# A change to a kernel

A Trainium2 kernel in Tile for eight cores. Each change is traced through the code before it is run; then its result is given, and at the end why.

## The inputs

From the reference program:

~~~python
kernel_name = 'mk_adaln_d1_jaxref_r4_555c22'
~~~

The reference program's inputs, by name, type and shape, before any split over the cores:

~~~text
L0_attn_x: bfloat16 [4, 512, 512]
L0_attn_Wq: bfloat16 [512, 2048]
L0_attn_bq: bfloat16 [2048]
L0_attn_Wk: bfloat16 [512, 2048]
L0_attn_bk: bfloat16 [2048]
L0_attn_Wv: bfloat16 [512, 2048]
L0_attn_bv: bfloat16 [2048]
L0_attn_Wo: bfloat16 [2048, 512]
L0_attn_bo: bfloat16 [512]
L0_ffn_gate_weight: bfloat16 [8, 512]
L0_ffn_w_gate: bfloat16 [8, 352, 512]
L0_ffn_w_up: bfloat16 [8, 352, 512]
L0_ffn_w_down: bfloat16 [8, 512, 352]
L0_ffn_sw_gate: bfloat16 [704, 512]
L0_ffn_sw_up: bfloat16 [704, 512]
L0_ffn_sw_down: bfloat16 [512, 704]
L0_c: bfloat16 [4, 512]
L0_wmod: bfloat16 [512, 3072]
~~~

## The kernel

This version passes the check below.

~~~python
from contextlib import ExitStack
import concourse.bass as bass
from concourse import mybir
from concourse.libnrt import PhysicalAddress, get_dma_mask_from_physical, logical_to_physical_core_id
BF = mybir.dt.bfloat16
F32 = mybir.dt.float32
I32 = mybir.dt.int32
ACT = mybir.ActivationFunctionType
ALU = mybir.AluOpType
AX = mybir.AxisListType
PSUM = bass.MemoryType.PSUM
ALL = [list(range(8))]
MESH = ("core_a", "core_b", "hbm")
P = 128
def phys_of(arm, rank):
    lg = arm.logical - arm.logical % 8 + rank
    return logical_to_physical_core_id(lg, arm.node_id_4, trn_type="TRN2")
def route(arm, rank):
    phys = phys_of(arm, rank)
    pa = PhysicalAddress.from_phys(phys, node_id=arm.node_id_4)
    return dict(pid=pa.pnc, routing_id=pa.rid, dma_engine_mask=get_dma_mask_from_physical(arm.pa.phys, phys))
def engines(arm, src, dst):
    return bin(get_dma_mask_from_physical(phys_of(arm, src), phys_of(arm, dst))).count("1")
def input_shard_spec():
    return {
        "L0_attn_x": (("core_a", "core_b"), None, None),
        "L0_c": (("core_a", "core_b"), None),
        "L0_attn_Wq": (None, "hbm"),
        "L0_attn_bq": ("hbm",),
        "L0_attn_Wk": (None, "hbm"),
        "L0_attn_bk": ("hbm",),
        "L0_attn_Wv": (None, "hbm"),
        "L0_attn_bv": ("hbm",),
        "L0_ffn_w_gate": (MESH, None, None),
        "L0_ffn_w_up": (MESH, None, None),
        "L0_ffn_w_down": (MESH, None, None),
        "L0_ffn_sw_gate": (MESH, None),
        "L0_ffn_sw_up": (MESH, None),
        "L0_ffn_sw_down": (None, MESH),
    }
def kernel(tc, ins, outs):
    nc = tc.nc
    out = outs[0]
    x_d = ins["L0_attn_x"]
    wq_d, wk_d, wv_d, wo_d = (ins["L0_attn_" + k] for k in ("Wq", "Wk", "Wv", "Wo"))
    bq_d, bk_d, bv_d, bo_d = (ins["L0_attn_" + k] for k in ("bq", "bk", "bv", "bo"))
    gw_d = ins["L0_ffn_gate_weight"]
    wmod_d, c_d = ins["L0_wmod"], ins["L0_c"]
    pid_s = nc.sync.partition_id()
    pid_v = nc.vector.partition_id()
    pid_g = nc.gpsimd.partition_id()
    SC = 1.0 / (128.0 ** 0.5)
    with ExitStack() as top:
        top.enter_context(tc.manual_schedule())
        pool = lambda name, bufs=1, **k: top.enter_context(tc.tile_pool(name=name, bufs=bufs, **k))
        per = pool("per")
        dram = pool("drm", space=bass.MemoryType.DRAM)
        w8 = pool("w8")
        xpool = pool("x2p")
        bab = pool("bab")
        px_ = pool("pexp", bufs=3)
        sp = pool("small", bufs=8)
        dp = pool("diag", bufs=2)
        pA = pool("pA", bufs=3, space=PSUM)
        pT = pool("pT", bufs=2, space=PSUM)
        pO = pool("pO", bufs=2, space=PSUM)
        pY = pool("pY", bufs=1, space=PSUM)
        gu = [[per.tile([P, 8, 2, 440], BF, name="gu%d%d" % (a, z)) for z in range(2)] for a in range(2)]
        wd = per.tile([P, 8, 3, 512], BF, name="wd")
        wdr = dram.tile([8, 56, 512], BF, name="wdr")
        grow = dram.tile([1, 512], F32, name="grow")
        cwr = dram.tile([1, 1024], BF, name="cwr")
        recd = dram.tile([4, 512, 512], BF, name="recd")
        wdc = per.tile([112, 4, 512], BF, name="wdc")
        ident = per.tile([P, P], BF, name="ident")
        maskb = per.tile([P, 512], BF, name="maskb")
        gab = per.tile([P, 512], F32, name="gab")
        gbb = per.tile([P, 512], F32, name="gbb")
        modc = per.tile([P, 16], F32, name="modc")
        col, sg = (per.tile([P, 4], F32, name=nm) for nm in ("col", "sg"))
        hl = per.tile([P, 2, 4], BF, name="hl")
        gwT = per.tile([P, 4, 8], BF, name="gwT")
        sc2 = per.tile([P, 4, 2], BF, name="sc2")
        mh = per.tile([P, 1], F32, name="mh")
        kT = per.tile([P, 8, 512], BF, name="kT")
        vv = per.tile([P, 4, 1024], BF, name="vv")
        kTp = per.tile([P, 8, 512], BF, name="kTp")
        vvp = per.tile([P, 4, 1024], BF, name="vvp")
        qT = per.tile([P, 16, 32, 8], BF, name="qT")
        oT = per.tile([P, 16, 256], BF, name="oT")
        xp = per.tile([P, 2, 512], BF, name="xp")
        one1 = per.tile([1, P], BF, name="one1")
        cxs = ExitStack()
        late = []
        def flush():
            while late:
                late.pop(0)()
        class Unit:
            def __init__(self, pr, u):
                self.pr, self.u = pr, u
                self.kk, self.vv = (kT, vv) if pr < 4 else (kTp, vvp)
                self.ib = 1 if u else 0
                self.heads = (2 * pr, 2 * pr + 1) if u == 0 else (2 * pr + u - 1,)
                self.nz = len(self.heads)
                self.w = 512 if u else 256
            def logits(self):
                w = self.w
                self.s = s = pA.tile([P, 512], F32, name="s", tag="a")
                for z, h in enumerate(self.heads):
                    nc.tensor.matmul(s[:, z * w:(z + 1) * w], lhsT=qT[:, h, self.ib * 16:(self.ib + 1) * 16, :].rearrange("p a b -> p (a b)"),
                                     rhs=self.kk[:, h % 8, 0:w], start=True, stop=True)
            def rowmax(self):
                self.nm = sp.tile([P, 2], F32, name="nm", tag="nm")
                w = self.w
                for z in range(self.nz):
                    x = self.s[:, z * w:(z + 1) * w]
                    nc.vector.tensor_tensor_reduce(out=x, in0=x, in1=maskb[:, 512 - w:512], scale=-1.0, scalar=3e38, op0=ALU.add, op1=ALU.min,
                                                   accum_out=self.nm[:, z:z + 1])
            def exps(self):
                self.sm = sp.tile([P, 2], F32, name="sm", tag="sm")
                self.p = px_.tile([P, 512], BF, name="p", tag="p")
                w = self.w
                for z in range(self.nz):
                    nc.scalar.activation(self.p[:, z * w:(z + 1) * w], self.s[:, z * w:(z + 1) * w], ACT.Exp, scale=-1.0, bias=self.nm[:, z:z + 1], accum_out=self.sm[:, z:z + 1])
            def recip(self):
                self.rs = sp.tile([P, 2], F32, name="rs", tag="rs")
                nc.vector.reciprocal(self.rs[:, 0:self.nz], self.sm[:, 0:self.nz])
            def diag(self):
                self.dg = dp.tile([P, 2, P], BF, name="dg", tag="dg")
                for z in range(self.nz):
                    nc.vector.tensor_scalar(out=self.dg[:, z, :], in0=ident[:], scalar1=self.rs[:, z:z + 1], scalar2=None, op0=ALU.mult)
            def turn(self):
                self.t = pT.tile([P, 512], F32, name="t", tag="t")
                self.blocks, at = [], 0
                for q in range(4):
                    f = 64 if (q + 1) * P % self.w == 0 else 0
                    nc.tensor.matmul(self.t[:, at:at + P - f], lhsT=self.p[:, q * P:(q + 1) * P], rhs=self.dg[:, q * P // self.w, f:P], start=True, stop=True)
                    self.blocks.append((f, at, at + P - f))
                    at += P - f
            def turned(self, copy):
                self.ts = px_.tile([P, 448], BF, name="ts", tag="ts")
                n = self.blocks[-1][2]
                copy(self.ts[:, 0:n], self.t[:, 0:n])
            def values(self):
                nsb = self.w // P
                if self.u < 2:
                    Unit.o = pO.tile([P, 2, P], F32, name="o", tag="o")
                for z, h in enumerate(self.heads):
                    for sb in range(nsb):
                        f, a0, a1 = self.blocks[z * nsb + sb]
                        nc.tensor.matmul(Unit.o[:, h % 2, f:P], lhsT=self.vv[:, sb, (h % 8) * P:(h % 8 + 1) * P], rhs=self.ts[:, a0:a1],
                                         start=(sb == 0), stop=(sb == nsb - 1))
            def valued(self):
                if self.u != 1:
                    nc.scalar.copy(oT[:, 2 * self.pr:2 * self.pr + 2, self.ib * P:(self.ib + 1) * P], Unit.o[:])
        with ExitStack() as ph1:
            ppool = lambda name, bufs=1, **k: ph1.enter_context(tc.tile_pool(name=name, bufs=bufs, **k))
            b4 = ppool("b4")
            e = ppool("early")
            cT = e.tile([P, 4], BF, name="cT")
            with nc.allow_non_contiguous_dma(reason="small"):
                nc.scalar.dma_start(out=cT[:], in_=c_d[0].rearrange("(n p) -> p n", p=P))
                bkc = e.tile([P, 8], BF, name="bkc")
                bqc = e.tile([P, 8], BF, name="bqc")
            xs = bab.tile([P, 4, 512], BF, name="xs", tag="bA")
            xv = x_d[0].rearrange("(n p) d -> p n d", p=P)
            for z in ((0, 1), (1, 2), (2, 4)):
                nc.sync.dma_start(out=xs[:, z[0]:z[1], :], in_=xv[:, z[0]:z[1], :])
            wmv = wmod_d.rearrange("(n p) f -> p n f", p=P)
            def load_wm(g, tag):
                w = (bab if tag == "bB" else b4).tile([P, 4, 512], BF, name="wm%d" % g, tag=tag)
                nc.sync.dma_start(out=w[:], in_=wmv[:, :, g * 512:(g + 1) * 512])
                return w
            wm0 = load_wm(0, "bB")
            wm1 = load_wm(1, "bC")
            wk = w8.tile([P, 4, 1024], BF, name="wk", tag="wA")
            wv = w8.tile([P, 4, 1024], BF, name="wv", tag="wB")
            wq = w8.tile([P, 4, 1024], BF, name="wq", tag="wC")
            wkv = wk_d.rearrange("(n p) f -> p n f", p=P)
            nc.sync.dma_start(out=wk[:, :, 0:256], in_=wkv[:, :, 0:256])
            nc.sync.dma_start(out=wk[:, :, 256:1024], in_=wkv[:, :, 256:1024])
            with nc.allow_non_contiguous_dma(reason="small"):
                nc.sync.dma_start(out=bkc[:], in_=bk_d.rearrange("(n p) -> p n", p=P))
            nc.sync.dma_start(out=wq[:], in_=wq_d.rearrange("(n p) f -> p n f", p=P))
            nc.sync.dma_start(out=wv[:], in_=wv_d.rearrange("(n p) f -> p n f", p=P))
            nc.gpsimd.memset(ident[:], 0.0)
            nc.gpsimd.affine_select(out=ident[:], in_=ident[:], compare_op=ALU.not_equal, fill=1.0, base=0,
                                    pattern=[[-1, P]], channel_multiplier=1)
            nc.gpsimd.memset(mh[:], -0.5)
            nc.gpsimd.memset(maskb[:, 0:256], 0.0)
            nc.gpsimd.memset(one1[:], 1.0)
            it = e.tile([P, 1], I32, name="it")
            it2 = e.tile([P, 1], I32, name="it2")
            nc.gpsimd.iota(it[:], pattern=[[0, 1]], base=0, channel_multiplier=1)
            si = e.tile([P, 256], BF, name="si")
            nc.gpsimd.iota(si[:], pattern=[[1, 256]], base=0, channel_multiplier=0, allow_small_or_imprecise_dtypes=True)
            zero = qT[:, 0:2].rearrange("p a b c -> p (a b c)")
            nc.vector.memset(zero, 0.0)
            heat = pY.tile([P, 512], F32, name="heat", tag="y")
            def warm(n):
                for _ in range(n):
                    nc.tensor.matmul(heat[:], lhsT=zero[:, 0:P], rhs=zero, start=True, stop=True)
            warm(10)
            cf = e.tile([P, 4], F32, name="cf")
            ce = e.tile([P, 4], F32, name="ce")
            stats = e.tile([P, 4, 6], F32, name="stats")
            mv = e.tile([P, 4, 2], F32, name="mv")
            rstd = e.tile([P, 4], F32, name="rstd")
            xn = b4.tile([P, 4, 512], BF, name="xn", tag="bD")
            hT = e.tile([P, 4, 512], BF, name="hT")
            def mod_parts(w, pool, tag):
                ps = pool.tile([P, 4, 2], F32, name="pmc", tag=tag)
                for m in range(4):
                    for k in range(4):
                        nc.tensor.matmul(ps[:, m, :], lhsT=w[:, k, m * P:(m + 1) * P], rhs=sc2[:, k, :], start=(k == 0), stop=(k == 3))
                return ps
            def mod_cols(w, slot, plus1):
                ps = mod_parts(w, pO, "o")
                dst = modc[:, slot * 4:slot * 4 + 4]
                def evac():
                    nc.vector.tensor_reduce(out=dst, in_=ps[:], axis=AX.X, op=ALU.add)
                    if plus1:
                        nc.vector.tensor_scalar(out=dst, in0=dst, scalar1=plus1, scalar2=None, op0=ALU.add)
                return evac
            def mod_rows(w, dst, half, pool, tag, row=None):
                ps = mod_parts(w, pool, tag)
                def signs():
                    nc.vector.tensor_reduce(out=col[:], in_=ps[:], axis=AX.X, op=ALU.add)
                    nc.vector.tensor_scalar(out=sg[:], in0=col[:], scalar1=0.0, scalar2=0.5, op0=ALU.is_ge, op1=ALU.subtract)
                    nc.vector.scalar_tensor_tensor(out=col[:], in0=col[:], scalar=2.0, in1=sg[:], op0=ALU.mult, op1=ALU.mult)
                late.append(signs)
                yield
                flush()
                nc.gpsimd.tensor_scalar(out=col[:], in0=col[:], scalar1=0.25, scalar2=2.0 * half, op0=ALU.max, op1=ALU.mult)
                nc.gpsimd.tensor_tensor(out=col[:], in0=col[:], in1=sg[:], op=ALU.mult)
                if row is not None:
                    with nc.allow_non_contiguous_dma(reason="small"):
                        nc.sync.dma_start(out=row[0].rearrange("(m p) -> p m", p=P), in_=col[:])
                    nc.sync.dma_start(out=dst[:], in_=row[:].to_broadcast([P, 512]))
                    return
                nc.gpsimd.tensor_copy(hl[:, 0, :], col[:])
                nc.gpsimd.tensor_tensor(out=hl[:, 1, :], in0=col[:], in1=hl[:, 0, :], op=ALU.subtract)
                yield
                yield
                yield
                bc = pool.tile([P, 512], F32, name="bc", tag=tag)
                for m in range(4):
                    for q in range(2):
                        nc.tensor.matmul(bc[:, m * P:(m + 1) * P], lhsT=hl[:, q, m:m + 1].to_broadcast([P, P]), rhs=ident[:], start=(q == 0), stop=(q == 1))
                late.append(lambda: nc.scalar.copy(dst[:], bc[:]))
                yield
            if True:
                nc.scalar.activation(ce[:], cT[:], ACT.Tanh, scale=0.5)
                nc.gpsimd.tensor_scalar(out=ce[:], in0=ce[:], scalar1=0.5, scalar2=0.5, op0=ALU.mult, op1=ALU.add)
                nc.gpsimd.tensor_tensor(out=cf[:], in0=ce[:], in1=cT[:], op=ALU.mult)
                nc.gpsimd.tensor_copy(sc2[:, :, 0], cf[:])
                nc.gpsimd.tensor_tensor(out=sc2[:, :, 1], in0=cf[:], in1=sc2[:, :, 0], op=ALU.subtract)
                for z in range(2):
                    for n in (2 * z, 2 * z + 1):
                        nc.vector.bn_stats(out=stats[:, n, :], in_=xs[:, n, :])
                    for n in (2 * z, 2 * z + 1):
                        nc.vector.bn_aggr(out=mv[:, n, :], in_=stats[:, n, :])
                    zz = slice(2 * z, 2 * z + 2)
                    nc.vector.tensor_scalar(out=rstd[:, zz], in0=mv[:, zz, 1], scalar1=1e-5, scalar2=None, op0=ALU.add)
                    nc.gpsimd.tensor_tensor(out=rstd[:, zz], in0=rstd[:, zz], in1=mh[:].to_broadcast([P, 2]), op=ALU.pow)
                warm(6)
                ev = [mod_cols(wm0, 0, 0.0)]
                warm(2)
                ev.append(mod_cols(wm1, 1, 1.0))
                for n in range(4):
                    nc.vector.tensor_scalar(out=xn[:, n, :], in0=xs[:, n, :], scalar1=mv[:, n, 0:1], scalar2=rstd[:, n:n + 1],
                                            op0=ALU.subtract, op1=ALU.mult)
                    if n > 1:
                        ev[n - 2]()
                for hc in range(4):
                    tp = (pT if hc < 2 else pA).tile([P, 512], BF, name="tp", tag="t" if hc < 2 else "a")
                    for n in range(4):
                        nc.tensor.transpose(tp[:, n * P:(n + 1) * P], xn[:, n, hc * P:(hc + 1) * P], ident[:])
                    if hc % 2 == 0:
                        nc.vector.tensor_scalar(out=hT[:, hc, :], in0=tp[:], scalar1=modc[:, 4 + hc:5 + hc], scalar2=modc[:, hc:hc + 1],
                                                op0=ALU.mult, op1=ALU.add)
                    else:
                        nc.scalar.activation(hT[:, hc, :], tp[:], ACT.Identity, bias=modc[:, hc:hc + 1], scale=modc[:, 4 + hc:5 + hc])
                nc.vector.tensor_scalar(out=it2[:], in0=it[:], scalar1=3, scalar2=3, op0=ALU.arith_shift_right, op1=ALU.logical_shift_left)
                tf = e.tile([P, 2], F32, name="tf")
                nc.vector.tensor_tensor(out=it2[:], in0=it2[:], in1=it[:], op=ALU.add)
                nc.vector.tensor_copy(tf[:, 0:1], it2[:])
                nc.vector.tensor_scalar(out=tf[:, 1:2], in0=tf[:, 0:1], scalar1=8.0, scalar2=None, op0=ALU.add)
                tj = e.tile([P, 1], F32, name="tj")
                nc.vector.tensor_copy(tj[:], tf[:, bass.ds(pid_v % 2, 1)])
                nc.vector.tensor_scalar(out=maskb[:, 256:512], in0=si[:], scalar1=tj[:], scalar2=-1e30, op0=ALU.is_gt, op1=ALU.mult)
                with nc.allow_non_contiguous_dma(reason="small"):
                    nc.gpsimd.dma_start(out=bqc[:], in_=bq_d.rearrange("(n p) -> p n", p=P))
                bvb = e.tile([P, 1024], BF, name="bvb")
                nc.gpsimd.dma_start(out=bvb[:], in_=bv_d.rearrange("(o f) -> o f", o=1).to_broadcast([P, 1024]))
                bkf = e.tile([P, 8], F32, name="bkf")
                bqf = e.tile([P, 8], F32, name="bqf")
                bqs = e.tile([P, 8], F32, name="bqs")
                nc.vector.tensor_copy(bkf[:], bkc[:])
                nc.vector.tensor_copy(bqf[:], bqc[:])
                nc.vector.tensor_scalar(out=bqs[:], in0=bqc[:], scalar1=SC, scalar2=None, op0=ALU.mult)
            hTr = e.tile([P, 2, 4, 256], BF, name="hTr")
            jg = pid_g % 2
            nc.gpsimd.tensor_copy(hTr[:, 0], hT[:, :, bass.ds(jg * 256, 256)])
            nc.gpsimd.tensor_copy(hTr[:, 1], hT[:, :, bass.ds(256 - jg * 256, 256)])
            raws = []
            for a in range(2):
                wr, ws = ins["L0_ffn_" + ("w_gate", "w_up")[a]], ins["L0_ffn_" + ("sw_gate", "sw_up")[a]]
                raw = bab.tile([P, 4, 512], BF, name="raw%d" % a, tag="b" + "AB"[a])
                raws.append(raw)
                nc.sync.dma_start(out=raw[:, 0:2, :], in_=wr[0, 0:256].rearrange("(n p) h -> p n h", p=P))
                nc.sync.dma_start(out=raw[0:96, 2, :], in_=wr[0, 256:352])
                nc.sync.dma_start(out=raw[96:128, 2, :], in_=ws[0:32])
                nc.sync.dma_start(out=raw[0:56, 3, :], in_=ws[32:88])
            rawd = b4.tile([P, 4, 512], BF, name="rawd", tag="bC")
            nc.sync.dma_start(out=rawd[:, :, 0:352], in_=ins["L0_ffn_w_down"][0].rearrange("(n p) f -> p n f", p=P))
            nc.sync.dma_start(out=rawd[:, :, 352:440], in_=ins["L0_ffn_sw_down"].rearrange("(n p) f -> p n f", p=P))
            gwr = e.tile([8, 512], BF, name="gwr")
            nc.gpsimd.dma_start(out=gwr[:], in_=gw_d[:, :])
            xr = x_d[0].rearrange("(i r z) d -> i r z d", i=2, r=16)
            for ib in range(2):
                nc.sync.dma_start(out=xp[:, ib, :], in_=xr[ib][:, bass.ds((pid_s % 2) * 8, 8), :])
            cx = cxs.enter_context(tc.collective(
                replica_groups=ALL, sems=9,
                shared_outs=[kTp[:], vvp[:], wd[:], wdr[:]] + [gu[a][z][:] for a in range(2) for z in range(2)]))
            def swap(i, dst, src):
                for arm in tc.SwitchCoreId([mybir.EngineType.Pool]):
                    to = route(arm, (arm.logical % 8) ^ 1)
                    cx.remote_dma(dst[:].rearrange("p a b -> p (a b)"), src[:].rearrange("p a b -> p (a b)"), remote_sem=cx.sems[i], **to)
            for h in range(8):
                ps = pA.tile([P, 512], F32, name="pk", tag="a")
                for k in (0, 1, 2, 3):
                    nc.tensor.matmul(ps[:], lhsT=wk[:, k, h * P:(h + 1) * P], rhs=hT[:, k, :], start=(k == 0), stop=(k == 3))
                nc.scalar.activation(kT[:, h, :], ps[:], ACT.Identity, bias=bkf[:, h:h + 1])
            wov = wo_d.rearrange("(z n p) f -> z p n f", p=P, z=2)
            wo0 = w8.tile([P, 8, 512], BF, name="wo0", tag="wA")
            nc.sync.dma_start(out=wo0[:], in_=wov[bass.ds(pid_s % 2, 1)].squeeze(0))
            swap(0, kTp, kT)
            waits = []
            def gather_gu(hz, mg, si_):
                for a in range(2):
                    pool, tag = ((pT, "t"), (pT, "t"), (pY, "y"), (pO, "o"))[2 * hz + a]
                    tp = pool.tile([P, 2, 512], BF, name="tp2", tag=tag)
                    for z in range(2):
                        for n in range(4):
                            w = 128 if n < 3 else 56
                            nc.tensor.transpose(tp[:, z, n * P:n * P + w], raws[a][0:w, n, (2 * hz + z) * P:(2 * hz + z + 1) * P], ident[0:w, 0:w])
                    def send(a=a, tp=tp):
                        if a:
                            nc.vector.tensor_copy(mg[:, 2 * a:2 * a + 2], tp[:, :, 0:440])
                        else:
                            nc.scalar.copy(mg[:, 2 * a:2 * a + 2], tp[:, :, 0:440])
                        inc = cx.remote_dma_broadcast_einops(gu[a][hz][:].rearrange("p r k f -> p r (k f)"), mg[:, 2 * a:2 * a + 2].rearrange("p k f -> p (k f)"),
                                                             remote_sem=cx.sems[si_ + a], repeat="R p f -> S p R f")
                        waits.append((cx.sems[si_ + a], inc, gu[a][hz][:]))
                    late.append(send)
                    yield
            def values(n, cc, pool, tag):
                ps = pool.tile([P, 512], F32, name="pv", tag=tag)
                for k in range(4):
                    nc.tensor.matmul(ps[:], lhsT=hT[:, k, n * P:(n + 1) * P], rhs=wv[:, k, cc * 512:(cc + 1) * 512], start=(k == 0), stop=(k == 3))
                late.append(lambda: nc.vector.tensor_tensor(out=vv[:, n, cc * 512:(cc + 1) * 512], in0=ps[:], in1=bvb[:, cc * 512:(cc + 1) * 512], op=ALU.add))
            def queries(half):
                for c2 in range(4):
                    ps = (pA, pY, pO)[half + half * (c2 % 2)].tile([P, 2, 8, 32], F32, name="pq", tag="ayo"[half + half * (c2 % 2)])
                    for z in range(2):
                        cb = 2 * c2 + z
                        for k in range(4):
                            nc.tensor.matmul(ps[:, z].rearrange("p a b -> p (a b)"), lhsT=wq[:, k, cb * P:(cb + 1) * P], rhs=hTr[:, half, k, :],
                                             start=(k == 0), stop=(k == 3))
                    def evac(c2=c2, ps=ps):
                        dst = qT[:, half * 8:half * 8 + 8]
                        for z in range(2):
                            cb = 2 * c2 + z
                            if c2 % 2:
                                nc.vector.tensor_scalar(out=dst[:, :, :, cb], in0=ps[:, z], scalar1=bqf[:, cb:cb + 1], scalar2=SC, op0=ALU.add, op1=ALU.mult)
                            else:
                                nc.scalar.activation(dst[:, :, :, cb], ps[:, z], ACT.Identity, bias=bqs[:, cb:cb + 1], scale=SC)
                    late.append(evac)
                    yield
            for _ in queries(0):
                flush()
            mgu0 = b4.tile([P, 4, 440], BF, name="mgu0", tag="bD")
            for _ in gather_gu(0, mgu0, 2):
                flush()
            values(0, 0, pO, "o")
            wo = [wo0[:, h, :] for h in range(8)]
            def landed(i, dst):
                for arm in tc.SwitchCoreId([mybir.EngineType.Pool]):
                    cx.wait_inc(cx.sems[i], bin(route(arm, (arm.logical % 8) ^ 1)["dma_engine_mask"]).count("1"), acquire=[dst[:]])
            def rest():
                for n, cc in ((1, 0), (0, 1), (1, 1)):
                    values(n, cc, pO, "o")
                    yield
                landed(0, kTp)
                for i, (n, cc) in enumerate(((2, 0), (3, 0), (2, 1), (3, 1))):
                    values(n, cc, *((pO, "o") if i % 2 else (pY, "y")))
                    yield
                swap(1, vvp, vv)
                wm2 = load_wm(2, "bD")
                mdw = w8.tile([P, 8, 512], BF, name="mdw", tag="wB")
                md = mdw[:, 0:4]
                nc.sync.dma_start(out=mdw[:, 4:8, :], in_=wmv[:, :, 4 * 512:5 * 512])
                wm4 = mdw[:, 4:8]
                for _ in queries(1):
                    yield
                rest.w35 = w35 = w8.tile([P, 8, 512], BF, name="w35", tag="wC")
                nc.sync.dma_start(out=w35[:, 0:4, :], in_=wmv[:, :, 3 * 512:4 * 512])
                wm3 = w35[:, 0:4]
                landed(1, vvp)
                mgu1 = xpool.tile([P, 4, 440], BF, name="mgu1", tag="x2")
                yield from gather_gu(1, mgu1, 4)
                nc.sync.dma_start(out=kT[:, 6, :], in_=bo_d.rearrange("(o f) -> o f", o=1).to_broadcast([P, 512]))
                wov1 = wov[bass.ds((pid_s + 1) % 2, 1)].squeeze(0)
                for z in range(2):
                    w = bab.tile([P, 4, 512], BF, name="wo1%d" % z, tag="b" + "AB"[z])
                    nc.sync.dma_start(out=w[:], in_=wov1[:, 4 * z:4 * z + 4, :])
                    wo.extend(w[:, h, :] for h in range(4))
                for n in range(4):
                    w = 128 if n < 3 else 56
                    tp = (pO if n % 2 else pY).tile([P, 512], BF, name="tp3", tag="yo"[n % 2])
                    for z in range(4):
                        nc.tensor.transpose(tp[0:w, z * P:(z + 1) * P], rawd[:, z, n * P:n * P + w], ident[:])
                    late.append(lambda n=n, w=w, tp=tp: nc.vector.tensor_copy(md[0:w, n, :], tp[0:w, :]))
                    if n % 2:
                        yield
                inc = cx.remote_dma_broadcast_einops(wd[:].rearrange("p r a f -> p r (a f)"), md[:, 0:3, :].rearrange("p a f -> p (a f)"), remote_sem=cx.sems[6], repeat="R p f -> S p R f")
                waits.append((cx.sems[6], inc, wd[:]))
                inc = cx.remote_dma_broadcast_einops(wdr[:], md[0:56, 3, :], remote_sem=cx.sems[7], repeat="R p f -> S R p f")
                waits.append((cx.sems[7], inc, wdr[:]))
                tp = pT.tile([P, 4, 8], BF, name="tpg", tag="t")
                for k in range(4):
                    nc.tensor.transpose(tp[:, k, :], gwr[:, k * P:(k + 1) * P], ident[0:8, 0:8])
                late.append(lambda: nc.vector.tensor_copy(gwT[:], tp[:]))
                yield from mod_rows(wm2, gab, 1.0, pO, "o")
                late.append(mod_cols(wm4, 3, 1.0))
                yield
                late.append(mod_cols(wm3, 2, 0.0))
                yield
            units = [Unit(pr, 0) for pr in range(4)] + [Unit(pr, u) for pr in range(4) for u in (1, 2)]
            units += [Unit(pr, 0) for pr in range(4, 8)] + [Unit(pr, u) for pr in range(4, 8) for u in (1, 2)]
            NU = len(units)
            def step(k):
                at = lambda i: units[i] if 0 <= i < NU else None
                if at(k + 4):
                    at(k + 4).logits()
                if at(k + 1):
                    at(k + 1).recip()
                if at(k + 2):
                    at(k + 2).exps()
                if at(k + 3):
                    at(k + 3).rowmax()
                if at(k + 1):
                    at(k + 1).diag()
                flush()
                if at(k - 2):
                    at(k - 2).values()
                if at(k):
                    at(k).turn()
                if at(k - 2):
                    at(k - 2).valued()
                if at(k):
                    at(k).turned(nc.scalar.copy if k < 10 or k > 18 or k % 3 else nc.vector.tensor_copy)
            fill = rest()
            HALF = 18
            def project(acc, ib, heads):
                for h in heads:
                    nc.tensor.matmul(acc[:], lhsT=oT[:, h, ib * P:(ib + 1) * P], rhs=wo[h], start=(h == 0), stop=(h == 15))
            acc0 = None
            for k in range(-4, HALF + 1):
                if k < 0:
                    next(fill, None)
                step(k)
                if k >= 0:
                    next(fill, None)
                if k >= 11:
                    if acc0 is None:
                        acc0 = pY.tile([P, 512], F32, name="acc0", tag="y")
                    project(acc0, 0, (2 * k - 22, 2 * k - 21))
            for _ in fill:
                flush()
            flush()
        wm5 = rest.w35[:, 4:8]
        nc.sync.dma_start(out=wm5, in_=wmv[:, :, 5 * 512:6 * 512])
        with ExitStack() as ph3:
            ppool = lambda name, bufs=1, **k: ph3.enter_context(tc.tile_pool(name=name, bufs=bufs, reuse_waits="tile", **k))
            F = ppool("ffn")
            g1 = ppool("g1", bufs=3)
            gl = ppool("gl", bufs=29)
            x2 = xpool.tile([P, 2, 512], F32, name="x2", tag="x2")
            guc = F.tile([P, 4, 2, 4, 2, 56], BF, name="guc")
            stats = F.tile([P, 2, 6], F32, name="st2")
            mv = F.tile([P, 2, 2], F32, name="mv2")
            rstd = F.tile([P, 2], F32, name="rstd2")
            xn = F.tile([P, 2, 512], BF, name="xn2")
            h2 = F.tile([P, 4, 256], BF, name="h2")
            cwb = F.tile([P, 2, 8, P], BF, name="cwb")
            def head(ib):
                acc = acc0
                if ib:
                    acc = head.acc
                    yield
                    project(acc, 1, (14, 15))
                    yield
                tmp = kT[:, 2 * ib:2 * ib + 2, :].rearrange("p a b -> p (a b)").bitcast(F32)
                nc.vector.tensor_tensor(out=tmp, in0=acc[:], in1=gab[:], op=ALU.mult)
                if ib:
                    yield
                (nc.gpsimd if ib else nc.vector).tensor_tensor(out=x2[:, ib, :], in0=x2[:, ib, :] if ib else res0, in1=tmp, op=ALU.add)
                yield
                if ib:
                    yield
                nc.vector.bn_stats(out=stats[:, ib, :], in_=x2[:, ib, :])
                if ib:
                    yield
                nc.vector.bn_aggr(out=mv[:, ib, :], in_=stats[:, ib, :])
                nc.vector.tensor_scalar(out=rstd[:, ib:ib + 1], in0=mv[:, ib, 1:2], scalar1=1e-5, scalar2=None, op0=ALU.add)
                nc.gpsimd.tensor_tensor(out=rstd[:, ib:ib + 1], in0=rstd[:, ib:ib + 1], in1=mh[:], op=ALU.pow)
                yield
                nc.vector.tensor_scalar(out=xn[:, ib, :], in0=x2[:, ib, :], scalar1=mv[:, ib, 0:1], scalar2=rstd[:, ib:ib + 1],
                                        op0=ALU.subtract, op1=ALU.mult)
                yield
                if ib:
                    yield
                    yield
                for q in range(2):
                    tp = (pT if ib else pA).tile([P, 2, P], BF, name="tph", tag="t" if ib else "a")
                    for z in range(2):
                        nc.tensor.transpose(tp[:, z, :], xn[:, ib, (2 * q + z) * P:(2 * q + z + 1) * P], ident[:])
                    for z in range(2):
                        hc = 2 * q + z
                        dst = h2[:, hc, ib * P:(ib + 1) * P]
                        if q:
                            nc.vector.tensor_scalar(out=dst, in0=tp[:, z, :], scalar1=modc[:, 12 + hc:13 + hc], scalar2=modc[:, 8 + hc:9 + hc],
                                                    op0=ALU.mult, op1=ALU.add)
                        else:
                            nc.scalar.activation(dst, tp[:, z, :], ACT.Identity, bias=modc[:, 8 + hc:9 + hc], scale=modc[:, 12 + hc:13 + hc])
                yield
                if ib:
                    yield
                lg = pT.tile([P, 8], F32, name="lg", tag="t")
                for k in range(4):
                    nc.tensor.matmul(lg[:], lhsT=h2[:, k, ib * P:(ib + 1) * P], rhs=gwT[:, k, :], start=(k == 0), stop=(k == 3))
                T = lambda nm, w, dt=F32: F.tile([P, w], dt, name="%s%d" % (nm, ib))
                pr_, nmx, zs, top8, sel, cw = T("prb", 8), T("nmx", 1), T("zs", 1), T("top8", 8), T("sel", 8), T("cw", 8, BF)
                nc.vector.tensor_reduce(out=nmx[:], in_=lg[:], axis=AX.X, op=ALU.max, negate=True)
                nc.scalar.activation(pr_[:], lg[:], ACT.Exp, bias=nmx[:], accum_out=zs[:])
                yield
                nc.vector.reciprocal(zs[:], zs[:])
                nc.vector.tensor_scalar(out=pr_[:], in0=pr_[:], scalar1=zs[:], scalar2=None, op0=ALU.mult)
                if ib:
                    yield
                nc.vector.max(out=top8[:], in_=pr_[:])
                nc.vector.scalar_tensor_tensor(out=sel[:], in0=pr_[:], scalar=top8[:, 1:2], in1=pr_[:], op0=ALU.is_ge, op1=ALU.mult)
                nc.vector.tensor_scalar(out=zs[:], in0=top8[:, 0:1], scalar1=top8[:, 1:2], scalar2=1e-20, op0=ALU.add, op1=ALU.add)
                if ib:
                    yield
                nc.vector.reciprocal(zs[:], zs[:])
                nc.vector.tensor_scalar(out=cw[:], in0=sel[:], scalar1=zs[:], scalar2=None, op0=ALU.mult)
                yield
                yield
                if ib:
                    with nc.allow_non_contiguous_dma(reason="small"):
                        nc.sync.dma_start(out=cwr[0].rearrange("(e p) -> p e", p=P), in_=cw[:])
                    nc.sync.dma_start(out=cwb[:, 1].rearrange("p e t -> p (e t)"), in_=cwr[:].to_broadcast([P, 1024]))
                    return
                for q in range(2):
                    cps = pT.tile([P, 4, P], F32, name="cps", tag="t")
                    for z in range(4):
                        nc.tensor.matmul(cps[:, z, :], lhsT=cw[:, 4 * q + z:4 * q + z + 1].to_broadcast([P, P]), rhs=ident[:], start=True, stop=True)
                    nc.scalar.copy(cwb[:, ib, 4 * q:4 * q + 4, :], cps[:])
                yield
            chunks = [(a, 3) for a in range(4)] + [(r, k) for r in range(8) for k in range(3)]
            NC_ = len(chunks)
            def hidden(ib, idx):
                r, k = chunks[idx]
                M = 128 if k < 3 else 112
                hidden.n += 1
                wide = hidden.wide and hidden.n % 2
                ps = ((pT if ib else pO) if wide else pA).tile([P, 2, P], F32, name="gup", tag=("t" if ib else "o") if wide else "a")
                for a in range(2):
                    for hc in range(4):
                        if k < 3:
                            w = gu[a][hc // 2][:, r, hc % 2, k * P:(k + 1) * P]
                        else:
                            w = guc[:, r, a, hc].rearrange("p a b -> p (a b)")
                        nc.tensor.matmul(ps[0:M, a, :], lhsT=w, rhs=h2[:, hc, ib * P:(ib + 1) * P], start=(hc == 0), stop=(hc == 3))
                s = g1.tile([P, P], F32, name="sil", tag="sil")
                nc.scalar.activation(s[0:M, :], ps[0:M, 0, :], ACT.Tanh, scale=0.5)
                nc.vector.scalar_tensor_tensor(out=s[0:M, :], in0=s[0:M, :], scalar=1.0, in1=ps[0:M, 0, :], op0=ALU.add, op1=ALU.mult)
                g = gl.tile([P, P], BF, name="gg", tag="gg")
                def product():
                    nc.vector.tensor_tensor(out=g[0:M, :], in0=ps[0:M, 1, :], in1=s[0:M, :], op=ALU.mult)
                    if k < 3:
                        n = 128 if k < 2 else 96
                        nc.gpsimd.tensor_tensor(out=g[0:n, :], in0=g[0:n, :], in1=cwb[0:n, ib, r, :], op=ALU.mult)
                if hidden.last:
                    hidden.last()
                hidden.last = product
                return g
            hidden.last, hidden.n, hidden.wide = None, 0, True
            def down(y, idx, g, c0, c1):
                r, k = chunks[idx]
                M = 128 if k < 3 else 112
                nc.tensor.matmul(y[:, 0:c1 - c0], lhsT=g[0:M, :], rhs=wd[:, r, k, c0:c1] if k < 3 else wdc[:, r, c0:c1],
                                 start=(idx == 0), stop=(idx == NC_ - 1))
            pend = []
            y0 = pY.tile([P, 512], F32, name="y0", tag="y")
            def chunk0(lag):
                if chunk0.next < NC_:
                    pend.append((chunk0.next, hidden(0, chunk0.next)))
                    chunk0.next += 1
                while len(pend) > lag:
                    idx, g = pend.pop(0)
                    down(y0, idx, g, 0, 512)
            chunk0.next = 0
            h0 = head(0)
            h1 = head(1)
            LAG = 6
            def residual(dst, ib):
                nc.gpsimd.tensor_tensor(out=dst, in0=kT[:, 6, :], in1=gab[:], op=ALU.mult)
                nc.gpsimd.tensor_tensor(out=dst, in0=dst, in1=xp[:, ib, :], op=ALU.add)
            res0 = kT[:, 4:6, :].rearrange("p a b -> p (a b)").bitcast(F32)
            residual(res0, 0)
            late.append(lambda: next(h0))
            for sem, inc, dst in waits[0:4]:
                cx.wait_inc(sem, inc, acquire=[dst])
            def gucs():
                for a in range(2):
                    for z in range(2):
                        for par in range(2):
                            nc.gpsimd.tensor_copy(guc[:, :, a, 2 * z:2 * z + 2, par, :],
                                                  gu[a][z][:].rearrange("p (r b) k f -> p r b k f", b=2)[:, :, par, :, 384:440])
                            if par:
                                yield
            gc = gucs()
            for _ in range(3):
                next(gc)
            for k in range(HALF + 1, NU + 2):
                step(k)
                late.append(lambda: next(h0, 0))
                if k > 19:
                    next(gc, 0)
                if k == 24:
                    residual(x2[:, 1, :], 1)
                if k == 19:
                    head.acc = pA.tile([P, 512], F32, name="acc1", tag="a")
                project(head.acc, 1, ((0, 1, 2), (3, 4, 5), (6, 7, 8), (9,), (10, 11), (12, 13), ())[k - 19])
                if k >= 22:
                    chunk0(8)
            flush()
            for sem, inc, dst in waits[4:]:
                cx.wait_inc(sem, inc, acquire=[dst])
            for q in range(2):
                nc.sync.dma_start(out=wdc[q * 56:(q + 1) * 56, :, :], in_=wdr[:].rearrange("(a b) p f -> b p a f", b=2)[q])
            for z, src in enumerate((vvp, vv)):
                nc.sync.dma_start(out=recd[2 * z:2 * z + 2].rearrange("b t f -> (b t f)").rearrange("(p f) -> p f", p=P),
                                  in_=src[:].rearrange("p a f -> p (a f)"))
            cxs.close()
            hidden.wide = True
            while next(h0, 0) is None or next(h1, 0) is None:
                chunk0(LAG)
            gbm = mod_rows(wm5, gbb, 0.5, pT, "t", grow)
            while chunk0.next < NC_:
                flush()
                next(gbm, 0)
                chunk0(LAG)
            ov = out.rearrange("b (i t) h -> i b t h", i=2)
            rv = recd[:].rearrange("b (i t) h -> i b t h", i=2)
            recv = recd[:].rearrange("b (i r j c) h -> b i r j c h", i=2, r=16, j=2)
            ob = w8.tile([P, 2, 512], BF, name="ob", tag="wC")
            with tc.collective(replica_groups=ALL, shared_outs=[recd[:]], sems=3) as cc:
                def send(i, ib, c0, c1, y):
                    w = c1 - c0
                    nc.vector.tensor_tensor(out=gab[:, c0:c1], in0=y[:, 0:w], in1=gbb[:, c0:c1], op=ALU.mult)
                    done = (nc.vector if ib else nc.gpsimd).tensor_tensor(out=ob[:, ib, c0:c1], in0=gab[:, c0:c1], in1=x2[:, ib, c0:c1], op=ALU.add)
                    for arm in tc.SwitchCoreId([mybir.EngineType.Pool]):
                        me = arm.logical % 8
                        cc.remote_dma(recv[me // 2, ib, :, me % 2, :, c0:c1], ob[:, ib, c0:c1], remote_sem=cc.sems[i], **route(arm, 0))
                        if me == 0:
                            cc.wait_inc(cc.sems[i], sum(engines(arm, r, 0) for r in range(8)), acquire=[rv[ib][:, :, c0:c1]])
                    return done
                def store(ib, c0, c1, after=None):
                    with tc.If(pid_s == 0):
                        st = nc.sync.dma_start(out=ov[ib][:, :, c0:c1], in_=rv[ib][:, :, c0:c1])
                        if after is not None:
                            tc.add_manual_dep(st.ins, after.ins.name, mybir.DependencyInfo(mybir.DependencyClass.Sync, mybir.DependencyReason.DATA))
                ya = pO.tile([P, 256], F32, name="ya", tag="o")
                yb = pO.tile([P, 256], F32, name="yb", tag="o")
                gs = []
                done = 0
                for idx in range(NC_):
                    gs.append(hidden(1, idx))
                    flush()
                    next(gbm, 0)
                    if pend:
                        chunk0(max(0, len(pend) - 1))
                        if not pend:
                            send(0, 0, 0, 512, y0)
                    else:
                        for _ in range(2):
                            if done < idx - 4:
                                down(ya, done, gs[done], 0, 256)
                                done += 1
                hidden.last()
                early = 9
                for idx in range(early):
                    down(yb, idx, gs[idx], 256, 512)
                while done < NC_:
                    down(ya, done, gs[done], 0, 256)
                    done += 1
                store(0, 0, 512)
                send(1, 1, 0, 256, ya)
                for idx in range(early, NC_):
                    down(yb, idx, gs[idx], 256, 512)
                store(1, 0, 256, send(2, 1, 256, 512, yb))
                store(1, 256, 512)
~~~

## The check

Each version is built for the chip and then run in the instruction-level simulator with its race detector on. The run must end, and the outputs must be finite and agree with the reference within bounds. A version can fail by a data race, a semaphore race, a deadlock, NaN or inf, wrong values, a read of memory that it has not written, or a refusal by the build. The simulator fills memory that was never written with NaN and refuses most reads of bytes that still belong to an earlier tile. Tile gives a tile its slot at its first write; tiles of one tag take their slots in the order in which the code first writes them, while other ready work may be reordered; a deadlock over slots is found when the kernel is built.

## Change 1, to the kernel above

~~~diff
--- before.py
+++ after.py
@@ -520,8 +520,8 @@
                 nc.vector.tensor_scalar(out=xn[:, ib, :], in0=x2[:, ib, :], scalar1=mv[:, ib, 0:1], scalar2=rstd[:, ib:ib + 1],
                                         op0=ALU.subtract, op1=ALU.mult)
                 yield
-                if ib:
-                    yield
+                yield
+                if ib:
                     yield
                 for q in range(2):
                     tp = (pT if ib else pA).tile([P, 2, P], BF, name="tph", tag="t" if ib else "a")
~~~

### Trace

1. The diff has one hunk, in `head(ib)`, between the write of `xn[:, ib, :]` and the transposes into `tph`. One `yield` moves out of `if ib:`. No operand, shape, tag, bank or semaphore is altered. What moves is where the generator pauses: the instructions after it are `nc.tensor.transpose(tp[:, z, :], xn...)` and the writes of `h2[:, hc, ib * P:(ib + 1) * P]`.

2. Count for `head(1)`. Before, one unconditional `yield` was followed by two under `if ib:`, which makes three. After, two unconditional ones and one under `if ib:` also make three. `h1` emits the same segments as before, so that half of the kernel is unaffected.

3. Count for `head(0)`. Before, there was one pause between `xn` and the transposes; now there are two. The segments per `next(h0)` are:
   - call 1: `tmp` and the add into `x2[:, 0, :]`
   - call 2: `bn_stats`, `bn_aggr`, `rstd`
   - call 3: `xn[:, 0, :]`
   - call 4: nothing (new)
   - call 5: transposes and the writes of `h2[:, :, 0:128]`
   - call 6: `lg` and the softmax start

   The transposes and `h2` were call 4 before the change.

4. Who drives `h0`? `late.append(lambda: next(h0))` stands before the loop, and in each trip `late.append(lambda: next(h0, 0))` follows `step(k)`. The queue is emptied by `flush()` inside `step(k)`. `late` is empty when the first lambda is added, because the earlier phase closes with `for _ in fill: flush()` and a further `flush()`. No segment of `head(0)` appends to `late`, so each step performs exactly one call.

5. Trips by hand. The unit list has 4 + 8 + 4 + 8 = 24 entries, so `NU` is 24 and `range(HALF + 1, NU + 2)` gives k = 19 to 25. `step(19)` performs call 1, `step(20)` call 2, `step(21)` call 3, `step(22)` call 4, `step(23)` call 5, and `step(25)`, the last, call 7.

6. Does anything read `h2` before call 5? The loop has `if k >= 22: chunk0(8)`. At k = 22, after `step(22)`, `chunk0.next` is 0, which is below `NC_` = 4 + 24 = 28, so `hidden(0, 0)` is called. Chunk 0 is `(0, 3)`, with M = 112, and its matmuls take `rhs=h2[:, hc, ib * P:(ib + 1) * P]` with ib = 0 for hc 0 to 3. In the passing code call 4 had emitted those writes in `step(22)`, just ahead. Now call 4 is empty, and the lambda that will make call 5 sits in `late` until `step(23)`.

7. Might another line write `h2` earlier? It is created by `h2 = F.tile([P, 4, 256], BF, name="h2")` in the new pool `ffn`, and its only writers are the two branches in `head`. `h1` is first advanced in `while next(h0, 0) is None or next(h1, 0) is None`, after the loop. There is no memset. So the eight matmuls of chunk 0 read all four columns blocks of `h2[:, :, 0:128]` ahead of any write to the tile.

8. Could scheduling put the write first? Dependencies follow the order in which instructions are traced, so a write traced later becomes a write after a read and is held behind the matmul. `tc.manual_schedule()` is entered as well, and TensorE runs its matmuls in program order, as the Trainium skill's TensorE page states. The transposes feeding `h2` are traced after chunk 0's matmuls. Nothing rescues the read.

9. Other operands of chunk 0: is `guc` ready? Three `next(gc)` calls precede the loop and k = 20 makes the fourth, so all four (a, z) pairs are copied. `waits[0:4]` acquire `gu`. These are sound; the gap is `h2` alone.

10. Later uses of `h0`: `while next(h0, 0) is None or next(h1, 0) is None` drains the remaining segments, one call later than before. `cwb[:, 0]` is also read by deferred `product()` calls. At k = 23 `hidden(0, 1)` emits chunk 0's product, but with k = 3 it skips `cwb`. The products that read `cwb` start with chunk 4, whose product is emitted in the call for chunk 5; whether call 9 lands ahead of that is secondary.

11. Weighing: the read of `h2` at k = 22 is certain on every schedule and precedes everything else affected. The tile holds no written bytes and has not had its first write. The forecast is a read of never-written memory; a NaN further on would only be its consequence.

Verdict before the run: it reads memory that it has not written, or goes out of bounds (chance of passing: 3 in 100).

### Result

The version read memory that it had not written, or went out of bounds.

~~~text
concourse.bass_interp.WorkerFailure: Worker process crashed during simulation: 1 (exit code 1), 2 (exit code 1), 4 (exit code 1), 5 (exit code 1), 6 (exit code 1), 7 (exit code 1)
Worker 1 raised RuntimeError: Attempt to read data for sbuf tensor h2_3277 (id: 198) accessed memory that's potentially conflicting with
- hT_222 (line 210, id: 49)
(The other workers' errors are in this exception's `raised`, and on stderr.)
~~~

## Trying a fix

Steps 6 and 7 found it: `h2_3277` (id 198) is read by chunk 0 at k = 22 before its first write, while its bytes still belong to `hT_222` (id 49) of the earlier phase. Chunk 0 has to start at k = 23, after call 5.

~~~diff
--- before.py
+++ after.py
@@ -647,5 +647,5 @@
                     head.acc = pA.tile([P, 512], F32, name="acc1", tag="a")
                 project(head.acc, 1, ((0, 1, 2), (3, 4, 5), (6, 7, 8), (9,), (10, 11), (12, 13), ())[k - 19])
-                if k >= 22:
+                if k >= 23:
                     chunk0(8)
             flush()
~~~

`step(23)` now traces the `h2` writes before chunk 0. Three chunks precede the drain loop instead of four, and call 9 of `h0` adds one trip, so later counts match the passing kernel. `cwb[:, 0]` is written in that trip, before chunk 4's product. By hand the `pA`, `pO` and `pT` slots free in order. The main risk is a slot cycle around `tph` or `gup` missed by that count. Chance of passing: 93 in 100.

The patched version passed the check.

The run confirms that with chunk 0 starting at k = 23 the check passes, and no slot cycle around `tph` or `gup` appeared. It was not run on a chip. The patch cures the fault and keeps the moved `yield`. It gives up the work of one chunk inside the attention loop, which the added trip of the `while` takes over. A second `next(h0)` queued before the loop is another place to mend, and no run tested it.

## Why change 1 failed

The rule comes from the stated check: most reads of bytes still belonging to an earlier tile are refused, and chunk 0's matmul read of `h2` is one of them. A dependency follows the order of the code, so a write traced after a read cannot supply it.

Before the change the fourth call, inside `step(22)`, wrote `h2` just ahead of chunk 0.

By the code a chip would be harmed: chunk 0 would multiply old bytes into `y0`, giving wrong values (not run).

The trace in hindsight. The forecast was right, by the true cause. Steps 5 and 6 decided it.

Step 11 is false in "a read of never-written memory": the message shows bytes still held as `hT`, which by the code was written earlier. So its "a NaN further on would only be its consequence" does not follow either; `hT` data would be read.

Step 10 left open whether call 9 precedes the `cwb` products. The code settles it: call 8 comes in the `flush()` after the loop and call 9 in the first trip of the `while`, before the product of chunk 4 is traced. It was no second fault, and the patched version is free of it too.

Step 2 is too wide in "that half of the kernel is unaffected": `h1` keeps its segments, but with one more call in `h0` it is first advanced in the second trip of the `while` instead of the first. In the patched version the second trip starts chunk 4, as the first trip does in the passing kernel, so `h1` keeps its place among the chunks there. In change 1 alone it moves to chunk 5, and no run tested that shift by itself.

To carry over. When a `yield` moves in a generator that a loop advances once per trip, recount which trip now emits each write, and compare it with the fixed trip number at which another line first reads that tile.
